# A change to a kernel

A Trainium2 kernel in raw Bass. Each change is traced through the code before it is run; then its result is given, and at the end why.

## The inputs

The reference program's inputs, by name, type and shape:

~~~text
x: float32 [2, 256, 128]
ctx_1024: float32 [2, 512, 128]
mask_BxSxS2_bk1: bool [2, 256, 512]
L0_attn_ln1_g: float32 [128]
L0_attn_ln1_b: float32 [128]
L0_attn_ln_g: float32 [128]
L0_attn_ln_b: float32 [128]
L0_attn_w1_w: float32 [128, 128]
L0_attn_w1_b: float32 [128]
L0_attn_v1_w: float32 [128, 128]
L0_attn_v1_b: float32 [128]
L0_attn_w2_w: float32 [128, 128]
L0_attn_w2_b: float32 [128]
L0_attn_conv_w: float32 [128, 1, 3]
L0_attn_dt_w: float32 [128, 128]
L0_attn_dt_b: float32 [128]
L0_attn_Bp_w: float32 [128, 16]
L0_attn_Bp_b: float32 [16]
L0_attn_Cp_w: float32 [128, 16]
L0_attn_Cp_b: float32 [16]
L0_attn_A_log: float32 [128, 16]
L0_attn_D_p: float32 [128]
L0_attn_ln2_g: float32 [128]
L0_attn_ln2_b: float32 [128]
L0_attn_ff1_w: float32 [128, 384]
L0_attn_ff1_b: float32 [384]
L0_attn_ff2_w: float32 [384, 128]
L0_attn_ff2_b: float32 [128]
L0_xattn_cos: float32 [512, 32]
L0_xattn_sin: float32 [512, 32]
L0_xattn_ln_lat_g: float32 [128]
L0_xattn_ln_lat_b: float32 [128]
L0_xattn_ln_ctx_g: float32 [128]
L0_xattn_ln_ctx_b: float32 [128]
L0_xattn_Wq: float32 [128, 1024]
L0_xattn_Wkv: float32 [128, 2048]
L0_xattn_Wo: float32 [1024, 128]
L0_xattn_bo: float32 [128]
L0_ffn_router_w: float32 [8, 128]
L0_ffn_expert_w1: float32 [8, 512, 128]
L0_ffn_expert_w2: float32 [8, 128, 512]
L1_attn_Wd_q_w: float32 [128, 64]
L1_attn_Wd_q_b: float32 [64]
L1_attn_Wu_q_w: float32 [64, 128]
L1_attn_Wu_q_b: float32 [128]
L1_attn_Wq_r_w: float32 [64, 128]
L1_attn_Wq_r_b: float32 [128]
L1_attn_Wk_r_w: float32 [128, 128]
L1_attn_Wk_r_b: float32 [128]
L1_attn_Wd_kv_w: float32 [128, 64]
L1_attn_Wd_kv_b: float32 [64]
L1_attn_Wu_k_w: float32 [64, 128]
L1_attn_Wu_k_b: float32 [128]
L1_attn_Wu_v_w: float32 [64, 128]
L1_attn_Wu_v_b: float32 [128]
L1_attn_Wo_w: float32 [128, 128]
L1_attn_Wo_b: float32 [128]
L1_xattn_Wq: float32 [128, 16, 8]
L1_xattn_bq: float32 [16, 8]
L1_xattn_Wk: float32 [128, 16, 8]
L1_xattn_bk: float32 [16, 8]
L1_xattn_Wv: float32 [128, 16, 8]
L1_xattn_bv: float32 [16, 8]
L1_xattn_Wo: float32 [16, 8, 128]
L1_xattn_bo: float32 [128]
L1_ffn_gate_w: float32 [32, 128]
L1_ffn_e_bias: float32 [32]
L1_ffn_up_w: float32 [32, 64, 128]
L1_ffn_down_w: float32 [32, 128, 64]
L1_ffn_shared_up_w: float32 [256, 128]
L1_ffn_shared_down_w: float32 [128, 256]
~~~

## The kernel

This version passes the check below. Parts that the changes do not touch are left out, as marked.

~~~python
from contextlib import ExitStack
import numpy as np
from concourse import mybir
P = 128
D = 128
B, T = 2, 256
N = B * T
NJ = N // P
CS = 512
NC_TILES = B * CS // P
STATE = 16
GD = P // STATE
NG = D // GD
H = 16
DH0 = 64
DH = 8
NPAIR = H // 2
HB = H // 2
NB = 2 * B
FF = 3
E0, F0 = 8, 512 // P
E1, I1 = 32, 64
C1 = E1 * I1 // P
# ... lines 24 to 29 stand in the diff
FAR = 3.0e38
VEC = {}
for _name, _width in (
# ... lines 33 to 35 left out
    ("Wu_q_b", 1), ("Wq_r_b", 1), ("Wq_s_b", 1), ("Wu_k_b", 1), ("Wk_r_b", 1), ("Wk_s_b", 1),
    ("bq", 1), ("bk", 1),
):
    VEC[_name] = (sum(w for _, w in VEC.values()), _width)
NVEC = sum(w for _, w in VEC.values())
ROWV = ("ln1_g", "ln1_b", "w2_b", "ff2_b", "bo0", "Wu_v_b", "Wo_b", "bv", "bo1")
NORMS = ("ln1", "ln", "ctx", "ln2", "post0", "lat", "post1", "post2", "post3", "post4", "post5")
def program(nc, a, out):
    f32, bf16, u8 = mybir.dt.float32, mybir.dt.bfloat16, mybir.dt.uint8
    ALU, ACT, AX = mybir.AluOpType, mybir.ActivationFunctionType, mybir.AxisListType
    ctx = ExitStack()
    with ctx:
        def sb(name, shape, dt=f32):
            return ctx.enter_context(nc.sbuf_tensor(name, shape, dt))
        def sem(name):
            return ctx.enter_context(nc.semaphore(name))
        def region(name, words):
            t = sb(name, [P, words])
            def take(at, shape, dt=f32):
                n = int(np.prod(shape[1:])) // {f32: 1, bf16: 2, u8: 4}[dt]
                piece = t[0:shape[0], at:at + n]
# ... lines 57 to 64 left out
        rowv = sb("rowv", [P, len(ROWV), D])
        ident = sb("ident", [P, P])
        w_mix = sb("w_mix", [P, 6, D])
        sel_y = sb("sel_y", [P, NG // 4, 32])
        w_ff = sb("w_ff", [P, 2 * FF, D])
        w_r0 = sb("w_r0", [P, E0])
        w_a1 = sb("w_a1", [P, 2 * 64 + 3 * P])
        w_u1 = sb("w_u1", [P, 3, P])
        rope1 = sb("rope1", [P, 2, T])
        w_x1 = sb("w_x1", [P, 4, D])
# ... lines 75 to 85 left out
        late = region("late", 8192)
        w_up0 = late(0, [P, E0, F0 * P])
        w_dn0 = late(4096, [P, E0, F0, D])
        qs = late(0, [P, H, N], bf16)
        v1 = {L: late(at, [P, nt, (H + 1) * 2 * DH])
# ... lines 91 to 96 stand in the diff
        cmf = late(4096, [E1, 2, N])
        def by_batch(t):
            return t.rearrange("p (b t) -> p b t", b=B)
        def v(name, i=0, rows=P):
            at = VEC[name][0] + i
            return vec[0:rows, at:at + 1]
        def rv4(name):
            return rowv[:, ROWV.index(name):ROWV.index(name) + 1, :].broadcast_to([P, NJ, D])
        x = sb("x", [P, NJ, D])
        x2 = sb("x2", [P, NJ, D])
        resid = sb("resid", [P, NJ, D])
        summed = sb("summed", [P, NJ, D])
        normed = sb("normed", [P, NJ, D])
# ... lines 110 to 114 left out
        xT = sb("xT", [P, N])
        cv = sb("cv", [P, 2, N])
        dtmp = sb("dtmp", [P, 3, N])
        mid = region("mid", 6144)
        x1p = mid(0, [P, B, T + 2])
        xc = mid(516, [P, N])
        gate = mid(1028, [P, N])
        Bn = mid(1540, [P, N])
        Cn = mid(2052, [P, N])
        dl = mid(2564, [P, 2, N])
        dparts = mid(3588, [P, 2, PARTS, N], bf16)
        nA = sb("nA", [P, 2, NG])
        big1, big2 = region("big1", 8192), region("big2", 8192)
        dA = big1(0, [P, 2, N])
        hs = big1(2048, [P, 4, N])
        hC = big1(4096, [P, 8, N])
        ffh = big2(0, [P, FF, N])
        quads = big2(4096, [PARTS * 32, 2, D // 32, N], bf16)
        ctx_r = region("ctx_r", 3 * 1024)
        rope0 = ctx_r(0, [P, 2, CS])
        cxnT = ctx_r(1024, [P, B * CS])
        cx = ctx_r(2048, [P, NC_TILES, D])
# ... lines 137 to 142 stand in the diff
        kt2 = big1(3072, [P, 2, CS])
        qT0 = big1(4096, [P, 2, N])
        ex = big1(5120, [P, 3, 1024])
        v0 = mid(0, [P, 2, NC_TILES, 2, DH0])
        esum = big2(1536, [P, 2, 2 * T])
        etot = big2(2560, [P, 2, 2 * T])
        ones0 = big2(3584, [P, DH0])
        rden = sb("rden", [P, NJ, H])
        aoT = big2(4096, [P, NPAIR, N])
# ... lines 152 to 157 left out
        eh0 = big1(0, [P, 2, F0, N])
        ks = {"a": big2(0, [P, H, N], bf16), "x": big1(0, [P, H, B * CS], bf16)}
        kxf = big2(4096, [P, B * CS])
        kxr = big2(4096 + B * CS, [P, B * CS])
        ex1 = big2(4096, [P, 3, 1024])
        qf = mid(0, [P, 2, N])
        latent = mid(1024, [P, N])
        nm = mid(2048, [HB, 2, T])
        nmp = mid(3072, [HB, 2, PARTS, T], bf16)
        og = mid(3840, [P, H // 4, N])
        mx = {"a": sb("mx_a", [P, NJ, H]), "x": sb("mx_x", [P, NJ, H])}
        ao1 = x2[:, :, :].rearrange("p j (h d) -> p j h d", h=H)
        aoT1 = w_mix[:, 0:NJ, :].rearrange("p a b -> p (a b)")
        mq8 = mid(0, [P, NJ, CS], u8)
        mk8 = mid(512, [P, B, CS // P, T], u8)
        mq = big2(7168, [P, NJ, CS], bf16)
        mk = sel(0, [P, B, CS // P, T], bf16)
        lg1 = late(5120, [P, 4, NJ, E1])
# ... lines 176 to 179 left out
        pr1 = sb("pr1", [P, 2, NJ, 8])
        cmb = sb("cmb", [P, NJ, E1])
# ... lines 182 to 190 stand in the diff
        norm_var = sem("norm_var")
        norm_rstd = sem("norm_rstd")
        norm_out = sem("norm_out")
        consts = sem("consts")
        dve_own, act_own, pool_own = sem("dve_own"), sem("act_own"), sem("pool_own")
        S = {k: sem(k) for k in (
# ... lines 197 to 200 left out
            "yv_done", "mo_ps", "res_ready", "x2_done", "ff_ps", "ff_act", "ff2_ps",
            "cxnT_ps", "cxnT_done",
            "k0_ps", "k0_mul", "k0_done", "q0_ps", "q0_done", "v0_ps", "v0_done", "s0_ps", "e0_exp",
            "e0_clip", "e0_used", "e0_sum", "e0_tot", "o0_ps", "o0_norm", "y0_ps",
            "xT_ps", "xT_done", "r0_ps", "r0_max", "r0_exp", "up0_ps", "up0_act", "dn0_ps",
            "dn0_acc", "stored",
            "cdown_ps", "cdown_done", "qk_ps", "qk_done", "va_ps", "va_done",
# ... lines 208 to 216 stand in the diff
                S[f"{L}_{k}"] = sem(f"{L}_{k}")
        def normed_tiles(name, j=None):
            tiles = [NC_TILES if n == "ctx" else NJ for n in NORMS[:NORMS.index(name) + 1]]
            return sum(tiles) if j is None else sum(tiles[:-1]) + j + 1
        def own(eng, chain):
            count = [0]
            def link(ins):
                count[0] += 1
                ins.then_inc(chain, 1)
                eng.wait_ge(chain, count[0])
            return link
        ORDER = ([(q, i) for two in ((0, 1), (2, 3)) for i in range(2) for q in two]
# ... lines 229 to 260 stand in the diff
            sp.dma_start(rowv[:], a["rowv"].partition_broadcast(P)).then_inc(ld["rowv"], 16)
            sp.dma_start(vec[:], a["vec"]).then_inc(ld["vec"], 16)
            sp.dma_start(ident[:], a["ident"]).then_inc(ld["ident"], 16)
# ... lines 264 to 276 left out
            sp.dma_start(w_u1[:], a["w_u1"]).then_inc(ld["a1"], 16)
# ... lines 278 to 281 left out
            for kind, parts in enumerate(("delta_parts", "dx_parts")):
                for q in (2, 3):
                    for i in range(PARTS):
                        sp.wait_ge(S[parts], i + 1)
                        sp.dma_start(quads[32 * i:32 * i + 32, kind, q, :],
                                     dparts[32 * q:32 * q + 32, kind, i, :]
                                     ).then_inc(S["late_quads"], 16)
            def spread_max(L):
                for k in range(NB):
                    b, h0 = k // 2, HB * (k % 2)
                    for i in range(PARTS):
                        sp.wait_ge(S[f"{L}_nm_done"], PARTS * k + i + 1)
                        sp.dma_start(qs[STACK + i:STACK + i + 1, h0:h0 + HB, b * T:(b + 1) * T],
# ... lines 295 to 316 stand in the diff
            sp.dma_start(sel_e, a["sel_e"]).then_inc(ld["e1"], 16)
            sp.wait_ge(norm_out, normed_tiles(NORMS[-1]))
# ... lines 319 to 321 left out
        def _(pool):
# ... lines 323 to 327 left out
            nc.gpsimd.memset(r1[:], -FAR).then_inc(consts, 1)
            nc.gpsimd.memset(t1[:], -FAR).then_inc(consts, 1)
# ... lines 330 to 335 stand in the diff
                nt = NC_TILES if name == "ctx" else NJ
                pool.wait_ge(norm_var, k + 1)
                link(nc.gpsimd.tensor_scalar(vareps[:, 0:nt], meanvar[:, k, 0:nt, 1], EPS, None,
                                             ALU.add))
# ... lines 340 to 347 left out
            nc.gpsimd.tensor_tensor(resid[:], x[:], rv4("w2_b"), ALU.add).then_inc(S["res_ready"], 1)
# ... lines 349 to 358 left out
            link(nc.gpsimd.tensor_tensor(resid[:], x[:], rv4("ff2_b"), ALU.add))
            nc.gpsimd.tensor_tensor(resid[:], resid[:], x2[:], ALU.add).then_inc(S["res_ready"], 1)
            def rotated0(c, b):
# ... lines 362 to 365 left out
                nc.gpsimd.tensor_tensor(kT0[:, c % 2, b * CS:(b + 1) * CS], kt1[:, n % 2, :],
                                        kt2[:, n % 2, :], ALU.add).then_inc(S["k0_done"], 1)
            for b in range(B):
# ... lines 369 to 373 left out
            nc.gpsimd.tensor_tensor(resid[:], x[:], rv4("bo0"), ALU.add).then_inc(S["res_ready"], 1)
            for n in range(4 * NPAIR):
                c, u = divmod(n, 4)
                b, s = divmod(u, 2)
# ... lines 378 to 381 left out
                nc.gpsimd.tensor_tensor(esum[:, s, :].rearrange("p (r t) -> p r t", r=2),
                                        e[:, :, 0, :], e[:, :, 1, :], ALU.add
                                        ).then_inc(S["e0_sum"], 1)
                if s == 1:
# ... lines 386 to 388 left out
                    nc.gpsimd.tensor_tensor(etot[:, b, :], esum[:, 0, :], esum[:, 1, :], ALU.add
                                            ).then_inc(S["e0_tot"], 1)
                if u < 2 and 2 <= c + 1 < NPAIR or n == 1:
# ... lines 392 to 408 stand in the diff
            root("post4")
            for m in range(1, SH + C1, 2):
# ... lines 411 to 415 left out
        def _(act):
            link = own(act, act_own)
            def to_cols(dst, bank, ready, done, scale=None, bias=None, n=1):
                act.wait_ge(S[ready], n)
                if scale is None:
                    nc.scalar.activation(dst, ps[:, bank, :], ACT.Copy).then_inc(S[done], 1)
                else:
                    nc.scalar.activation(dst, ps[:, bank, :], ACT.Identity, scale=scale,
                                         bias=bias).then_inc(S[done], 1)
# ... lines 425 to 428 left out
            nc.scalar.activation(x1p[:, :, 1:T + 1], ps[:, 1, :].rearrange("p (b t) -> p b t", b=B),
                                 ACT.Identity, bias=v("w1_b")).then_inc(S["x1p_done"], 1)
            act.wait_ge(S["v1_ps"], 1)
            nc.scalar.activation(gate[:], ps[:, 2, :], ACT.Silu, bias=v("v1_b")
# ... lines 433 to 488 left out
            for c in range(NPAIR):
                for u in range(4):
# ... lines 491 to 498 left out
                    if c < NPAIR - 1:
                        for kind in ((), ("q",), ("v0",), ("v1",))[u]:
                            if kind == "q" or c:
                                evac0(c + 1, kind)
            for i in range(2):
                act.wait_ge(S["kx_ps"], i + 1)
                nc.scalar.activation(kxf[:, i * 512:(i + 1) * 512], ps[:, 4 + i, :], ACT.Identity,
                                     bias=v("bk")).then_inc(S["kx_done"], 1)
# ... lines 507 to 516 left out
                                         ).then_inc(S["up0_act"], 1)
            to_cols(xT[:], 0, "xT_ps", "xT_done", n=5)
# ... lines 519 to 532 stand in the diff
                    act.wait_ge(S[f"{L}_s_ps"], n + 1)
                    if n >= 3:
                        act.wait_ge(S[f"{L}_e_used"], n - 2)
                    nc.scalar.activation(ex1[:, n % 3, :].rearrange("p (r n) -> p r n", r=2),
                                         ps[:, 2 * (n % 2):2 * (n % 2) + 2, :], ACT.Exp, scale=scale
# ... lines 538 to 546 stand in the diff
            nc.scalar.activation(lg1[:, 0], ps[:, 1, 0:NJ * E1].rearrange("p (j e) -> p j e", j=NJ),
# ... lines 548 to 559 left out
        def _(dve):
            link = own(dve, dve_own)
            def layernorm(name, src, dst, meanwhile=None):
                k = NORMS.index(name)
# ... lines 564 to 579 left out
            def split(src, parts, rest, done, before=0, op=None, by=None):
                if op is None:
                    nc.vector.tensor_copy(parts[0], src).then_inc(done, 1)
                    dve.wait_ge(done, before + 1)
                    link(nc.vector.tensor_tensor(rest, src, parts[0], ALU.subtract))
                else:
                    nc.vector.tensor_scalar(parts[0], src, by, None, op).then_inc(done, 1)
                    dve.wait_ge(done, before + 1)
                    link(nc.vector.scalar_tensor_tensor(rest, src, by, parts[0], op, ALU.subtract))
                nc.vector.tensor_copy(parts[1], rest).then_inc(done, 1)
                dve.wait_ge(done, before + 2)
                nc.vector.tensor_tensor(parts[2], rest, parts[1], ALU.subtract).then_inc(done, 1)
            def gather_fours(L, fs=range(H // 4)):
                for f in fs:
                    for i in range(PARTS):
                        ins = nc.vector.tensor_copy(fours[32 * i:32 * i + 32, f, :],
                                                    parts1["q" + L][32 * f:32 * f + 32, i, :])
                    ins.then_inc(S[f"{L}_fours"], 1)
# ... lines 598 to 611 left out
            nc.vector.scalar_tensor_tensor(cv3[:, 0], x1p[:, :, 2:T + 2], v("conv", 2), cv3[:, 1],
                                           ALU.mult, ALU.add).then_inc(S["conv_done"], 1)
# ... lines 614 to 637 left out
            for s in range(NG):
# ... lines 639 to 645 left out
                nc.vector.tensor_tensor_scan(hs[:, s % 4, :], dA[:, s % 2, :], dBx, 0.0,
                                             ALU.mult, ALU.add).then_inc(S["scan_done"], 1)
# ... lines 648 to 654 left out
            dve.wait_ge(S["res_ready"], 1)
# ... lines 656 to 674 left out
            def add_and_norm(bank, ready, n, res, name, meanwhile=None):
                dve.wait_ge(S[ready], n)
                dve.wait_ge(S["res_ready"], res)
# ... lines 678 to 680 left out
            def normed0(c, b):
                dve.wait_ge(S["o0_ps"], 2 * c + b + 1)
                dst = aoT[:, c, b * T:(b + 1) * T]
# ... lines 684 to 720 left out
            link(nc.vector.tensor_reduce(den0[:, 0, :], g0[:, 2], AX.X, ALU.add))
# ... lines 722 to 725 left out
            for e in range(E0):
# ... lines 727 to 729 left out
                for j in range(NJ):
                    ins = nc.vector.scalar_tensor_tensor(
                        summed[:, j, :], ps[:, 5 + e % 2, j * D:(j + 1) * D], g0[:, 3, j, e:e + 1],
                        summed[:, j, :] if e else x[:, j, :], ALU.mult, ALU.add)
                ins.then_inc(S["dn0_acc"], 1)
                if e == 0:
                    dve.wait_ge(ld["mask"], 48)
# ... lines 737 to 742 stand in the diff
                    split(kxf, [parts1["kx"][:, i, :] for i in range(3)], kxr, S["x_k_parts"])
            dve.wait_ge(S["dn0_acc"], E0)
            layernorm("post2", summed[:], x)
            def values_of(L):
                return v1[L][:, :, 0:H * 2 * DH].rearrange("p j (h w) -> p j h w", h=H)[:, :, :, 0:DH]
            def rotated(i, banks, biases, dst, done):
                dve.wait_ge(S["qk_ps"], 3 * i + 1)
                cos = rope1[:, 0:1, :].broadcast_to([P, B, T])
                sin = rope1[:, 1:2, :].broadcast_to([P, B, T])
                by_b = lambda t: t.rearrange("p (b t) -> p b t", b=B)
                nc.vector.scalar_tensor_tensor(by_b(dtmp[:, 0, :]), by_b(ps[:, banks[1], :]), v(biases[1]),
                                               cos, ALU.add, ALU.mult)
                dve.wait_ge(S["qk_ps"], 3 * i + 2)
                link(nc.vector.scalar_tensor_tensor(by_b(dtmp[:, 1, :]), by_b(ps[:, banks[2], :]),
                                                    v(biases[2]), sin, ALU.add, ALU.mult))
                dve.wait_ge(S["qk_ps"], 3 * i + 3)
                link(nc.vector.scalar_tensor_tensor(dtmp[:, 2, :], ps[:, banks[0], :], v(biases[0]),
                                                    dtmp[:, 0, :], ALU.add, ALU.add))
                nc.vector.tensor_tensor(dst, dtmp[:, 2, :], dtmp[:, 1, :], ALU.add).then_inc(done, 1)
                dve.wait_ge(done, i + 1)
            dve.wait_ge(S["ones"], 1)
            for i in range(2):
                dve.wait_ge(S["vx_ps"], i + 1)
                nc.vector.tensor_tensor(
                    values_of("x")[:, 4 * i:4 * i + 4],
                    ps[:, 7 - 4 * i, :].rearrange("p (j h d) -> p j h d", j=4, h=H),
                    rv4("bv").rearrange("p j (h d) -> p j h d", h=H), ALU.add
                ).then_inc(S["vx_done"], 1)
# ... lines 771 to 791 stand in the diff
                    nc.vector.tensor_tensor_reduce(ps[:, bank, :], ps[:, bank, :],
                                                   mq[:, 2 * b + q, :], 1.0, -FAR, ALU.add, ALU.max,
                                                   dst).then_inc(S[f"{L}_redmax"], 1)
                else:
# ... lines 796 to 808 stand in the diff
                    dve.wait_ge(S[f"{L}_oT_ps"], g + 1)
                    t = ps[:, 6 + g % 2, :].rearrange("p (j h r) -> p j h r", j=NJ, h=4)
                    rd = rden[:, :, 4 * g:4 * g + 4]
                    link(nc.vector.reciprocal(rd, t[:, :, :, DH]))
                    if factor != 1.0:
                        link(nc.vector.tensor_scalar(rd, rd, factor, None, ALU.mult))
                    for j in range(NJ):
                        ins = nc.vector.tensor_tensor(
                            ao1[:, j, 4 * g:4 * g + 4, :], t[:, j, :, 0:DH],
# ... lines 818 to 831 stand in the diff
                        if b and g:
                            normed_rows(g - 1)
# ... lines 834 to 841 stand in the diff
            dve.wait_ge(S["qk_ps"], 7)
# ... lines 843 to 849 stand in the diff
            link(nc.vector.tensor_scalar(lg1[:, 1], lg1[:, 0], 1.0, None, ALU.add))
            link(nc.vector.reciprocal(lg1[:, 2], lg1[:, 1]))
            dve.wait_ge(ld["e1"], 16 * 6)
            link(nc.vector.tensor_tensor(lg1[:, 3], lg1[:, 2],
                                         eb[:, :].rearrange("p (o e) -> p o e", o=1)
                                         .broadcast_to([P, NJ, E1]), ALU.add))
            sc = lg1[:, 3].rearrange("p j (g i) -> p j g i", i=4)
            best, other = pr1[:, 0], pr1[:, 1]
            link(nc.vector.tensor_tensor(best, sc[:, :, :, 0], sc[:, :, :, 1], ALU.add))
            for i, k in ((0, 2), (0, 3), (1, 2), (1, 3), (2, 3)):
                link(nc.vector.tensor_tensor(other, sc[:, :, :, i], sc[:, :, :, k], ALU.add))
# ... lines 861 to 915 left out
        def _(pe):
            def mm(o, lhsT, rhs, start=True, stop=True, shared=False):
                return nc.tensor.matmul(o, lhsT, rhs, start=start, stop=stop, skip_group_check=shared)
# ... lines 919 to 930 left out
            pe.wait_ge(ld["ident"], 16)
# ... lines 932 to 934 left out
            mm(ps[:, 1, :], w_mix[:, 0, :], xT[:]).then_inc(S["w1_ps"], 1)
            mm(ps[:, 2, :], w_mix[:, 1, :], xT[:]).then_inc(S["v1_ps"], 1)
# ... lines 937 to 940 left out
            mm(ps[:, 3, :], w_mix[:, 2, :], xc[:]).then_inc(S["dt_ps"], 1)
            mm(ps[:, 4, :], w_mix[:, 3, :], xc[:])
            mm(ps[:, 5, :], w_mix[:, 4, :], xc[:]).then_inc(S["BC_ps"], 1)
# ... lines 944 to 955 left out
            def project0(c, step):
# ... lines 957 to 967 left out
                elif step == 2:
                    pe.wait_ge(S["k0_mul"], 2 * (B * c + 1) + 2)
                    mm(ps[:, 6, :], w_x0[:, c, 3, :], xT[:]).then_inc(S["q0_ps"], 1)
# ... lines 971 to 980 left out
            for s, (q, i) in enumerate(ORDER):
# ... lines 982 to 987 left out
                mm(ps[:, s % 2, :], sel_g[:, i, :], quads[:, 0, q, :]).then_inc(S["spread_d"], 1)
# ... lines 989 to 1008 left out
            for c in range(FF):
                mm(ps[:, 1 + c, :], w_ff[:, c, :], xT[:]).then_inc(S["ff_ps"], 1)
# ... lines 1011 to 1014 left out
            def logits0(n):
# ... lines 1016 to 1019 left out
                for k in range(2):
                    for r in range(2):
                        at = b * CS + (2 * s + k) * P
# ... lines 1023 to 1058 left out
            mm(ps[:, 3, :], w_x0[:, 0, 3, :], xT[:]).then_inc(S["q0_ps"], 1)
# ... lines 1060 to 1063 left out
            for n in range(4 * NPAIR):
# ... lines 1065 to 1067 left out
                elif n == 2:
                    pe.wait_ge(S["k0_mul"], 8)
                    mm(ps[:, 6, :], w_x0[:, 1, 3, :], xT[:]).then_inc(S["q0_ps"], 1)
# ... lines 1071 to 1085 left out
            output0(NPAIR - 1).then_inc(S["y0_ps"], 1)
# ... lines 1087 to 1101 left out
            for j in range(NJ):
                ins = mm(ps[:, 4, j * E0:(j + 1) * E0], xT[:, j * P:(j + 1) * P], w_r0[:])
            ins.then_inc(S["r0_ps"], 1)
            def up0(e):
                for c in range(F0):
# ... lines 1107 to 1109 left out
                    mm(ps[:, n % 3, :], w_up0[:, e, c * P:(c + 1) * P], xT[:]
# ... lines 1111 to 1123 left out
            mm(ps[:, 1, :], w_a1[:, 0:128], xT[:]).then_inc(S["cdown_ps"], 1)
            pe.wait_ge(S["vx_done"], 2)
            for i in range(2):
                mm(ps[:, (2, 7)[i], :], w_a1[:, (1 + i) * P:(2 + i) * P], xT[:]
# ... lines 1128 to 1178 stand in the diff
                        pe.wait_ge(S[f"{L}_e_exp"], n - 1)
                    if g % 2 == 0 and k == 0:
                        pe.wait_ge(S[f"{L}_nm_stack{g // 2}"], 16 * PARTS * (b + 1))
                    for r in range(2):
                        bank = 2 * (n % 2) + r
# ... lines 1184 to 1191 stand in the diff
                                         False, i == 1, True)
                    ins.then_inc(S[f"{L}_s_ps"], 1)
                def values(n):
                    b, g, k = n // (4 * nk), n // nk % 4, n % nk
                    i = n // nk
# ... lines 1197 to 1204 stand in the diff
                             ex1[:, n % 3, r * T:(r + 1) * T],
                                 k == 0, k == nk - 1)
                    ins.then_inc(S[f"{L}_e_used"], 1)
                def out_rows(g):
                    if g == 0:
                        pe.wait_ge(S[f"{L}_nm_done"], PARTS * NB)
# ... lines 1211 to 1213 left out
                    for j in range(NJ):
                        ins = nc.tensor.transpose(ps[:, 6 + g % 2, j * P:(j + 1) * P],
# ... lines 1216 to 1245 stand in the diff
                    ins = nc.tensor.transpose(ps[:, 6, j * P:(j + 1) * P],
                                              ao1[:, j, :, :].rearrange("p h d -> p (h d)"), ident[:])
# ... lines 1248 to 1254 left out
            mm(ps[:, 4, :], w_x1[:, 0, :], xT[:]).then_inc(S["qk_ps"], 1)
# ... lines 1256 to 1261 left out
            for j in range(NJ):
                ins = mm(ps[:, 1, j * E1:(j + 1) * E1], xT[:, j * P:(j + 1) * P], w_g1[:])
            ins.then_inc(S["g1_ps"], 1)
            def up1(m):
# ... lines 1266 to 1270 left out
                mm(ps[:, UP1[m % 4], :], w, xT[:]).then_inc(S["up1_ps"], 1)
# ... lines 1272 to 1291 left out
            for c in range(C1 + 1):
                if c < C1:
                    if c >= 2:
                        pe.wait_ge(S["h1_done"], c - 1)
                    mm(ps[:, 5 + c % 2, :], sel_e[:, c, :], cms[:]).then_inc(S["cb_ps"], 1)
# ... lines 1297 to 1331 left out
def _layout(i):
# ... lines 1333 to 1337 left out
    half = np.arange(P) ^ (DH0 // 2)
# ... lines 1339 to 1398 left out
~~~

## The check

Each version is built for the chip and then run in the instruction-level simulator with its race detector on. The run must end, and the outputs must be finite and agree with the reference within bounds. A version can fail by a data race, a semaphore race, a deadlock, NaN or inf, wrong values, a read of memory that it has not written, or a refusal by the build. The simulator fills memory that was never written with NaN and refuses most reads of bytes that still belong to an earlier tile. The race detector takes semaphore waits and drains, with what follows from them, as order. Queue order serves between TensorE's matmuls and transposes, except in the row-tile case below; on another engine it does not order a compute instruction's write after an earlier compute instruction's read, whatever the distance. It also counts as data races, when nothing orders them, two engines on one PSUM bank and 32-partition quadrant, reads included; two matmuls from different row tiles of one tiling mode into one bank and quadrant; and two Pool instructions in which different Q7 cores both read or both write the same 16 partitions, the cores being counted from each operand's start partition. A wait on an engine's compute instruction covers its earlier compute instructions. Most reads of SBUF or PSUM bytes last written under another tensor's name are refused, padding included.

## Change 1, to the kernel above

~~~diff
--- before.py
+++ after.py
@@ -24,6 +24,7 @@
 SH = 256 // P
 PARTS = 3
 STACK = PARTS * PARTS * DH
+ROWS = STACK + PARTS
 EPS = 1e-5
 CLIP = 11.0
 BIG = 2.0 ** 100
@@ -91,6 +92,7 @@
               for L, nt, at in (("x", NC_TILES, 4096), ("a", NJ, 4096 + NC_TILES * (H + 1) * 2 * DH))}
         v1_all = late(4096, [P, (NC_TILES + NJ) * (H + 1) * 2 * DH])
         sel_s = late(7680, [PARTS * 32, 4, P], bf16)
+        sel_k = late(7936, [PARTS * 32, 4, P], bf16)
         rl = late(0, [P, 4, N])
         cms = late(3072, [PARTS * E1, N], bf16)
         cmp_ = late(3328, [E1, PARTS, N], bf16)
@@ -137,6 +139,9 @@
         parts1 = {"qa": ctx_r(0, [P, PARTS, N], bf16), "ka": ctx_r(768, [P, PARTS, N], bf16),
                   "qx": ctx_r(0, [P, PARTS, N], bf16), "kx": ctx_r(1536, [P, PARTS, B * CS], bf16)}
         fours = attn_w(2 * C1 * P, [PARTS * 32, H // 4, N], bf16)
+        fours_k = big2(4096, [PARTS * 32, H // 4, N], bf16)
+        ones_sb = big2(8000, [P, PARTS * H * B * CS // P], bf16)
+        ones_col = sb("ones_col", [P, 1])
         cxT = ctx_r(2048, [P, B * CS])
         kT0 = big1(0, [P, 2, B * CS])
         kt1 = big1(2048, [P, 2, CS])
@@ -182,9 +187,10 @@
         hh = big2(0, [P, C1, N])
         hsh = big1(0, [P, SH, N])
         ps = ctx.enter_context(nc.psum_tensor("ps", [P, 8, 512], f32))
-        SPREADS = B * H // 2
-        scr = {k: nc.dram_tensor(f"parts_{k}", [P, PARTS, w], bf16, kind="Internal").ap()
-               for k, w in (("ka", N), ("kx", B * CS))}
+        SPREADS = {"a": [(kind, b, f) for b in range(B) for f in range(H // 4) for kind in "kq"],
+                   "x": [("q", b, f) for b in range(B) for f in range(H // 4)]}
+        scr_kx = nc.dram_tensor("parts_kx", [P, PARTS, B * CS], bf16, kind="Internal").ap()
+        ones_rows = nc.dram_tensor("ones_rows", [PARTS, H, B * CS], bf16, kind="Internal").ap()
         ld = {k: sem(f"loaded_{k}") for k in (
             "x", "vec", "rowv", "ident", "mix", "sel", "cx", "cxT", "ff", "rope0", "x0", "e0", "a1",
             "x1", "mask", "e1", "sel_s")}
@@ -208,9 +214,10 @@
             "kx_ps", "kx_done", "vx_ps", "vx_done", "mask_done",
             "g1_ps", "g1_exp", "cmb_done", "cmbT_ps", "cms_done", "up1_ps", "relu_done", "cb_ps",
             "h1_done", "sq_even", "sq_odd", "y1_ps", "rope_signed", "ones",
-            "x_scr", "a_scr0", "a_scr1", "a_scr2")}
+            "x_scr", "x_stack", "ones_sb", "ones_rows", "ones_col", "sel_k", "a_k_parts",
+            "x_k_parts", "act_fours")}
         for L in "ax":
-            for k in ("ones", "q_parts", "k_parts", "stack", "fours", "spread_ps", "spread", "smax_ps",
+            for k in ("q_parts", "fours", "spread_ps", "spread", "smax_ps",
                       "redmax", "mT_ps", "nm_done", "nm_stack0", "nm_stack1", "s_ps", "e_exp",
                       "e_used", "o_sb",
                       "oT_ps", "o_norm", "aT_ps", "aT_done", "y_ps"):
@@ -229,32 +236,52 @@
                  + [(q, i) for i in (2, 3) for q in range(4)])
         SUMMED = ((0, 1, 4, 5), (2, 3, 6, 7), (8, 9, 10, 11), (12, 13, 14, 15))
         KEYS = {"a": T, "x": CS}
-        MT_BANK = (4, 7, 7, 7)
-        AHEAD = {"a": 8, "x": 13}
+        AHEAD = {"a": 24, "x": 29}
         def row_steps(L):
             return 2 * HB * KEYS[L] // 512
-        def row_bank(L, m):
-            return 6 + m % 2 if m >= row_steps(L) + AHEAD[L] else m % 4
-        def rows_beside(L, n):
-            m = row_steps(L) + AHEAD[L] + 2 * n
-            return [(i,) + divmod(i, row_steps(L)) for i in (m, m + 1) if i < NB * row_steps(L)]
-        def last_rows(L, n):
-            for _, k, i in rows_beside(L, n):
-                if i == row_steps(L) - 1:
-                    return [k]
-            return []
+        def row_of(L, m):
+            k, i = divmod(m, row_steps(L))
+            return k, i % 2, HB * (k % 2) + i // 2 * (512 // KEYS[L])
+        def first_slots(L):
+            slots = []
+            for m in range(AHEAD[L]):
+                slots.append(("row", m))
+                if m % row_steps(L) == 1 and m > 1:
+                    slots.append(("max", m // row_steps(L) - 1))
+            return slots
+        def later_slots(L, n):
+            m = AHEAD[L] + 2 * n
+            slots = []
+            for i in (m, m + 1):
+                if i % row_steps(L) == 0 and 0 < i <= NB * row_steps(L):
+                    slots.append(("max", i // row_steps(L) - 1))
+                if i < NB * row_steps(L):
+                    slots.append(("row", i))
+            return slots
+        def placed_slots(L):
+            later = [(n, s) for n in range(B * (H // 4) * KEYS[L] // P) for s in later_slots(L, n)]
+            return ([(None, s, i % 4) for i, s in enumerate(first_slots(L))]
+                    + [(n, s, 6 + i % 2) for i, (n, s) in enumerate(later)])
+        def slots_beside(L, n):
+            return [(s, bank) for at, s, bank in placed_slots(L) if at == n]
+        def before_in_bank(L, slot):
+            placed = placed_slots(L)
+            at = [s for _, s, _ in placed].index(slot)
+            same = [s for n, s, bank in placed[:at]
+                    if bank == placed[at][2] and (n is None) == (placed[at][0] is None)]
+            return same[-1] if same else None
         UP1 = (2, 3, 0, 1)
         def hidden(m):
             return hsh[:, m, :] if m < SH else hh[:, m - SH, :]
         block = ctx.enter_context(nc.Block())
-        def stack(eng, L, pieces):
-            for c in pieces:
-                eng.wait_ge(S[f"a_scr{c // PARTS}" if L == "a" else "x_scr"], 16)
-                if DH * c == 64:
-                    eng.wait_ge(S[f"{L}_ones"], 1)
-                eng.dma_start(ks[L][DH * c:DH * c + DH, :, :],
-                              scr["k" + L][:, c // PARTS, :].rearrange("(h d) t -> d h t", d=DH)
-                              ).then_inc(S[f"{L}_stack"], 16)
+        def stack_x(sp, half):
+            heads = slice(HB * half, HB * half + HB)
+            for c in range(PARTS * PARTS):
+                sp.dma_start(ks["x"][DH * c:DH * c + DH, heads, :],
+                             scr_kx[P // 2 * half:P // 2 * half + P // 2, c // PARTS, :]
+                             .rearrange("(h d) t -> d h t", d=DH)).then_inc(S["x_stack"], 16)
+            sp.dma_start(ks["x"][STACK:ROWS, heads, :], ones_rows[:, heads, :]
+                         ).then_inc(S["x_stack"], 16)
         @block.sync
         def _(sp):
             sp.dma_start(x[:], a["x"]).then_inc(ld["x"], 16)
@@ -295,22 +322,23 @@
                                      nmp[:, k % 2, i, :]).then_inc(S[f"{L}_nm_stack{k % 2}"], 16)
             sp.wait_ge(S["cxnT_ps"], 2)
             sp.dma_start(cxT, a["cxT"]).then_inc(ld["cxT"], 16)
+            sp.wait_ge(S["ones_sb"], 1)
+            sp.dma_start(ones_rows.rearrange("i h t -> (i h t)").rearrange("(p t) -> p t", p=P),
+                         ones_sb).then_inc(S["ones_rows"], 16)
+            sp.wait_ge(S["ones_rows"], 16)
             sp.wait_ge(S["y0_ps"], 1)
             sp.dma_start(mq8, a["mq8"]).then_inc(ld["mask"], 16)
             sp.dma_start(mk8, a["mk8"]).then_inc(ld["mask"], 16)
             sp.dma_start(w_up1, a["w_up1"]).then_inc(ld["e1"], 16)
             sp.dma_start(w_dn1, a["w_dn1"]).then_inc(ld["e1"], 16)
             sp.wait_ge(S["x_k_parts"], PARTS)
-            sp.dma_start(scr["kx"], parts1["kx"]).then_inc(S["x_scr"], 16)
+            sp.dma_start(scr_kx, parts1["kx"]).then_inc(S["x_scr"], 16)
+            sp.wait_ge(S["x_scr"], 16)
+            stack_x(sp, 1)
             sp.wait_ge(S["dn0_ps"], E0)
             sp.dma_start(sel_s, a["sel_s"]).then_inc(ld["sel_s"], 16)
-            stack(sp, "x", range(0, 8))
-            for i in range(PARTS):
-                sp.wait_ge(S["a_k_parts"], i + 1)
-                sp.dma_start(scr["ka"][:, i, :], parts1["ka"][:, i, :]
-                             ).then_inc(S[f"a_scr{i}"], 16)
-            stack(sp, "a", range(0, 5))
-            stack(sp, "x", (8,))
+            sp.dma_start(sel_k, a["sel_s"]).then_inc(ld["sel_s"], 16)
+            stack_x(sp, 0)
             spread_max("a")
             spread_max("x")
             sp.wait_ge(S["x_s_ps"], B * (H // 4) * (CS // P))
@@ -330,6 +358,7 @@
             nc.gpsimd.memset(ones0, 1.0).then_inc(consts, 1)
             nc.gpsimd.memset(dA.rearrange("p i (b t) -> p i b t", b=B)[:, :, :, 0:1], 0.0
                              ).then_inc(consts, 1)
+            nc.gpsimd.memset(ones_sb, 1.0).then_inc(S["ones_sb"], 1)
             pool.wait_ge(consts, 8)
             def root(name):
                 k = NORMS.index(name)
@@ -392,17 +421,11 @@
                     rotated0(c + 1, u)
             root("post1")
             link(nc.gpsimd.memset(sel1, -FAR))
-            pool.wait_ge(S["y0_ps"], 1)
-            nc.gpsimd.memset(ks["a"][64:P, :, :], 1.0).then_inc(S["a_ones"], 1)
-            pool.wait_ge(S["a_ones"], 1)
             pool.wait_ge(S["dn0_ps"], E0)
             nc.gpsimd.memset(v1_all, 1.0).then_inc(S["ones"], 1)
             root("post2")
             pool.wait_ge(norm_out, normed_tiles("post2"))
             nc.gpsimd.tensor_tensor(resid[:], x[:], rv4("Wo_b"), ALU.add).then_inc(S["res_ready"], 1)
-            pool.wait_ge(S["res_ready"], 4)
-            nc.gpsimd.memset(ks["x"][64:P, :, :], 1.0).then_inc(S["x_ones"], 1)
-            pool.wait_ge(S["x_ones"], 1)
             root("post3")
             pool.wait_ge(norm_out, normed_tiles("post3"))
             nc.gpsimd.tensor_tensor(resid[:], x[:], rv4("bo1"), ALU.add).then_inc(S["res_ready"], 1)
@@ -519,14 +542,29 @@
             act.wait_ge(S["cdown_ps"], 1)
             nc.scalar.activation(latent, ps[:, 1, :], ACT.Identity, bias=v("Wd_b")
                                  ).then_inc(S["cdown_done"], 1)
+            def gather_fours(name, f, dst):
+                for i in range(PARTS):
+                    ins = nc.scalar.activation(dst[32 * i:32 * i + 32, f, :],
+                                               parts1[name][32 * f:32 * f + 32, i, :], ACT.Copy)
+                ins.then_inc(S["act_fours"], 1)
             def attend(L):
-                for n in range(SPREADS):
-                    b, h = divmod(2 * n, H)
+                for n, (kind, b, f) in enumerate(SPREADS[L]):
+                    if L == "x" and 1 <= n < H // 4:
+                        gather_fours("qx", n, fours)
                     act.wait_ge(S[f"{L}_spread_ps"], n + 1)
-                    nc.scalar.activation(
-                        qs[:, h:h + 2, b * T:(b + 1) * T],
-                        ps[:, 5 + n % 2, :].rearrange("p (h t) -> p h t", h=2), ACT.Copy
-                    ).then_inc(S[f"{L}_spread"], 1)
+                    bank = 4 + 2 * (n % 2)
+                    four = ps[:, bank:bank + 2, :].rearrange("p a (h t) -> p (a h) t", h=2)
+                    to = (slice(4 * f, 4 * f + 4), slice(b * T, (b + 1) * T))
+                    if kind == "q":
+                        nc.scalar.activation(qs[(slice(0, P),) + to], four, ACT.Copy
+                                             ).then_inc(S[f"{L}_spread"], 1)
+                    else:
+                        nc.scalar.activation(ks["a"][(slice(0, ROWS),) + to], four[0:ROWS],
+                                             ACT.Identity, bias=ones_col[0:ROWS, :]
+                                             ).then_inc(S[f"{L}_spread"], 1)
+                    if L == "a" and n == 0:
+                        for f in (2, 3):
+                            gather_fours("ka", f, fours_k)
                 nk = KEYS[L] // P
                 scale = 1.0 / float(np.sqrt(np.float32(H + 64 + 64))) if L == "a" else 1.0
                 for n in range(B * (H // 4) * nk):
@@ -538,9 +576,19 @@
                                          ).then_inc(S[f"{L}_e_exp"], 1)
                 act.wait_ge(S[f"{L}_aT_ps"], 1)
                 nc.scalar.activation(aoT1[:], ps[:, 6, :], ACT.Copy).then_inc(S[f"{L}_aT_done"], 1)
-            stack(act, "a", range(5, 9))
+            act.wait_ge(ld["sel_s"], 32)
+            by_parts = lambda t: t[:, :, 0:STACK].rearrange("p h (a i d) -> p h a i d", a=PARTS, i=PARTS)
+            for i in range(PARTS):
+                ins = nc.scalar.activation(by_parts(sel_k)[:, :, i], by_parts(sel_s)[:, :, :, i],
+                                           ACT.Copy)
+            ins.then_inc(S["sel_k"], 1)
+            act.wait_ge(S["a_k_parts"], PARTS)
+            for f in (0, 1):
+                gather_fours("ka", f, fours_k)
+            act.wait_ge(S["ones_col"], 1)
             attend("a")
             to_cols(xT[:], 0, "xT_ps", "xT_done", n=6)
+            act.wait_ge(S["x_q_parts"], PARTS)
             attend("x")
             to_cols(xT[:], 0, "xT_ps", "xT_done", n=7)
             act.wait_ge(S["g1_ps"], 1)
@@ -737,6 +785,9 @@
                     nc.vector.tensor_scalar(mq[:], mq8[:], -BIG, None, ALU.mult
                                             ).then_inc(S["mask_done"], 1)
                     nc.vector.tensor_copy(mk[:], mk8[:]).then_inc(S["mask_done"], 1)
+                    dve.wait_ge(ld["ident"], 16)
+                    nc.vector.tensor_reduce(ones_col[:], ident[:, STACK:ROWS], AX.X, ALU.add
+                                            ).then_inc(S["ones_col"], 1)
                 if e == 1:
                     dve.wait_ge(S["kx_done"], 2)
                     dve.wait_ge(S["vx_ps"], 2)
@@ -771,21 +822,19 @@
             dve.wait_ge(ld["a1"], 48)
             rotated(0, (1, 2, 7), ("Wu_k_b", "Wk_r_b", "Wk_s_b"), qf[:, 1, :], S["qk_done"])
             split(qf[:, 1, :], [parts1["ka"][:, i, :] for i in range(3)], cv[:, 1, :], S["a_k_parts"])
-            rotated(1, (3, 4, 5), ("Wu_q_b", "Wq_r_b", "Wq_s_b"), qf[:, 0, :], S["qk_done"])
+            rotated(1, (3, 0, 6), ("Wu_q_b", "Wq_r_b", "Wq_s_b"), qf[:, 0, :], S["qk_done"])
             split(qf[:, 0, :], [parts1["qa"][:, i, :] for i in range(3)], cv[:, 0, :], S["a_q_parts"])
             dve.wait_ge(S["a_q_parts"], PARTS)
             gather_fours("a", (0,))
             dve.wait_ge(S["va_ps"], 1)
             nc.vector.tensor_tensor(
-                values_of("a"), ps[:, 6, :].rearrange("p (j h d) -> p j h d", j=NJ, h=H),
+                values_of("a"), ps[:, 2, :].rearrange("p (j h d) -> p j h d", j=NJ, h=H),
                 rv4("Wu_v_b").rearrange("p j (h d) -> p j h d", h=H), ALU.add
             ).then_inc(S["va_done"], 1)
             gather_fours("a", (1, 2, 3))
-            def row_max(L, m, k, i):
+            def row_max(L, m, bank):
+                k, q, h = row_of(L, m)
                 heads, b = 512 // KEYS[L], k // 2
-                q, h = divmod(i * heads, HB)
-                h += HB * (k % 2)
-                bank = row_bank(L, m)
                 dve.wait_ge(S[f"{L}_smax_ps"], m + 1)
                 dst = mx[L][:, 2 * b + q, h:h + heads]
                 if L == "x":
@@ -796,13 +845,19 @@
                     nc.vector.tensor_reduce(
                         dst, ps[:, bank, :].rearrange("p (h k) -> p h k", h=heads), AX.X, ALU.max
                     ).then_inc(S[f"{L}_redmax"], 1)
-            def minus_max(L, k):
+            def minus_max(L, k, bank):
                 m = k % 2
                 dve.wait_ge(S[f"{L}_mT_ps"], k + 1)
                 if k >= 2:
                     dve.wait_ge(S[f"{L}_nm_stack{m}"], 16 * PARTS * (k // 2))
-                split(ps[0:HB, MT_BANK[k], 0:T], [nmp[:, m, i, :] for i in range(3)],
+                split(ps[0:HB, bank, 0:T], [nmp[:, m, i, :] for i in range(3)],
                       nm[:, m, :], S[f"{L}_nm_done"], PARTS * k, ALU.mult, -1.0)
+            def empty_slot(L, slot, bank):
+                kind, i = slot
+                if kind == "row":
+                    row_max(L, i, bank)
+                else:
+                    minus_max(L, i, bank)
             def attend(L, factor):
                 nk = KEYS[L] // P
                 def normed_rows(g):
@@ -818,14 +873,11 @@
                             rden[:, j, 4 * g:4 * g + 4].rearrange("p (h o) -> p h o", o=1)
                             .broadcast_to([P, 4, DH]), ALU.mult)
                     ins.then_inc(S[f"{L}_o_norm"], 1)
-                for m in range(row_steps(L) + AHEAD[L]):
-                    k, i = divmod(m, row_steps(L))
-                    row_max(L, m, k, i)
-                    if i == row_steps(L) - 1:
-                        minus_max(L, k)
+                for slot, bank in slots_beside(L, None):
+                    empty_slot(L, slot, bank)
                 for n in range(B * 4 * nk):
-                    for m, k, i in rows_beside(L, n):
-                        row_max(L, m, k, i)
+                    for slot, bank in slots_beside(L, n):
+                        empty_slot(L, slot, bank)
                     if n % nk == nk - 1:
                         i = n // nk
                         b, g = divmod(i, H // 4)
@@ -834,8 +886,6 @@
                         dve.wait_ge(S[f"{L}_e_used"], n + 1)
                         nc.vector.tensor_copy(og[:, g, b * T:(b + 1) * T], ps[:, 4 + i % 2, 0:T]
                                               ).then_inc(S[f"{L}_o_sb"], 1)
-                    for k in last_rows(L, n):
-                        minus_max(L, k)
                 normed_rows(H // 4 - 1)
             attend("a", 1.0)
             add_and_norm(7, "a_y_ps", 1, 4, "post3")
@@ -843,7 +893,7 @@
             split(ps[:, 4, :], [parts1["qx"][:, i, :] for i in range(3)], cv[:, 0, :], S["x_q_parts"],
                   0, ALU.add, v("bq"))
             dve.wait_ge(S["x_q_parts"], PARTS)
-            gather_fours("x")
+            gather_fours("x", (0,))
             attend("x", 1.0 / float(np.sqrt(np.float32(DH))))
             add_and_norm(7, "x_y_ps", 1, 5, "post4")
             dve.wait_ge(S["g1_exp"], 1)
@@ -1128,51 +1178,68 @@
                    ).then_inc(S["qk_ps"], 1)
             pe.wait_ge(S["cdown_done"], 1)
             mm(ps[:, 1, :], w_u1[64:128, 0, :], latent[64:128, :]).then_inc(S["qk_ps"], 1)
-            for i in (1, 2, 0):
-                mm(ps[:, 3 + i, :], w_u1[0:64, i, :], latent[0:64, :]).then_inc(S["qk_ps"], 1)
+            for bank, i in ((0, 1), (6, 2), (3, 0)):
+                mm(ps[:, bank, :], w_u1[0:64, i, :], latent[0:64, :]).then_inc(S["qk_ps"], 1)
+            pe.wait_ge(S["qk_done"], 1)
             for j in range(NJ):
-                ins = mm(ps[:, 6, j * D:(j + 1) * D], latent[64:128, j * P:(j + 1) * P],
+                ins = mm(ps[:, 2, j * D:(j + 1) * D], latent[64:128, j * P:(j + 1) * P],
                          w_u1[64:128, 1, :])
             ins.then_inc(S["va_ps"], 1)
+            pe.wait_ge(S["sel_k"], 1)
             def attend(L):
                 heads, nk = 512 // KEYS[L], KEYS[L] // P
-                heads_per_spread = 2 // heads
-                pe.wait_ge(ld["sel_s"], 16)
+                pe.wait_ge(ld["sel_s"], 32)
                 def spread(n):
-                    b, h = divmod(2 * n, H)
-                    pe.wait_ge(S[f"{L}_fours"], h // 4 + 1)
-                    if L == "a" and n == 1:
-                        pe.wait_ge(S["va_done"], 1)
+                    kind, b, f = SPREADS[L][n]
+                    if kind == "k":
+                        pe.wait_ge(S["act_fours"], f + 1)
+                    elif L == "x" and f:
+                        pe.wait_ge(S["act_fours"], H // 4 + f)
+                    else:
+                        pe.wait_ge(S[f"{L}_fours"], f + 1)
                     if n >= 2:
                         pe.wait_ge(S[f"{L}_spread"], n - 1)
-                    for r in range(2):
-                        ins = mm(ps[:, 5 + n % 2, r * T:(r + 1) * T], sel_s[:, h % 4 + r, :],
-                                 fours[:, h // 4, b * T:(b + 1) * T])
+                    for r in range(4):
+                        dst = ps[:, 4 + 2 * (n % 2) + r // 2, r % 2 * T:(r % 2 + 1) * T]
+                        if kind == "q":
+                            ins = mm(dst, sel_s[:, r, :], fours[:, f, b * T:(b + 1) * T])
+                        else:
+                            ins = mm(dst[0:ROWS], sel_k[:, r, 0:ROWS], fours_k[:, f, b * T:(b + 1) * T])
                     ins.then_inc(S[f"{L}_spread_ps"], 1)
-                def rows(m, k, i):
+                def spreads_after(m):
+                    if L == "a":
+                        return range(4) if m < 0 else [4 + m // 2] if m % 2 and 4 + m // 2 < 16 else []
+                    return range(2) if m < 0 else [2 + m // 4] if m % 4 == 1 and 2 + m // 4 < 8 else []
+                def bank_free(slot):
+                    before = before_in_bank(L, slot)
+                    if before and before[0] == "row":
+                        pe.wait_ge(S[f"{L}_redmax"], before[1] + 1)
+                    elif before:
+                        pe.wait_ge(S[f"{L}_nm_done"], PARTS * before[1] + 2)
+                def rows(m, bank):
+                    k, q, h0 = row_of(L, m)
                     b = k // 2
-                    q, h0 = divmod(i * heads, HB)
-                    h0 += HB * (k % 2)
                     j = 2 * b + q
-                    bank = row_bank(L, m)
-                    if m >= 4:
-                        pe.wait_ge(S[f"{L}_redmax"], m - (1 if bank >= 6 else 3))
-                    if bank == 7:
-                        pe.wait_ge(S[f"{L}_nm_done"], PARTS * (k - 1) + 2)
-                    if i < HB // heads:
-                        pe.wait_ge(S[f"{L}_spread"], (b * H + h0) // 2 + 1)
+                    pe.wait_ge(S[f"{L}_spread"], SPREADS[L].index(("q", b, h0 // 4)) + 1)
                     for h in range(heads):
                         ins = mm(ps[:, bank, h * KEYS[L]:(h + 1) * KEYS[L]],
-                                 qs[:, h0 + h, j * P:(j + 1) * P],
-                                 ks[L][:, h0 + h, b * KEYS[L]:(b + 1) * KEYS[L]])
+                                 qs[0:ROWS, h0 + h, j * P:(j + 1) * P],
+                                 ks[L][0:ROWS, h0 + h, b * KEYS[L]:(b + 1) * KEYS[L]])
                     ins.then_inc(S[f"{L}_smax_ps"], 1)
-                def max_cols(k):
+                def max_cols(k, bank):
                     b, h0 = k // 2, HB * (k % 2)
                     pe.wait_ge(S[f"{L}_redmax"], (k + 1) * row_steps(L))
                     for q in range(2):
-                        ins = nc.tensor.transpose(ps[0:HB, MT_BANK[k], q * P:(q + 1) * P],
+                        ins = nc.tensor.transpose(ps[0:HB, bank, q * P:(q + 1) * P],
                                                   mx[L][:, 2 * b + q, h0:h0 + HB], ident[:])
                     ins.then_inc(S[f"{L}_mT_ps"], 1)
+                def fill_slot(slot, bank):
+                    kind, i = slot
+                    bank_free(slot)
+                    if kind == "row":
+                        rows(i, bank)
+                    else:
+                        max_cols(i, bank)
                 def logits(n):
                     b, g, k = n // (4 * nk), n // nk % 4, n % nk
                     if n >= 2:
@@ -1184,8 +1251,8 @@
                         for i in range(2):
                             h = 4 * g + 2 * r + i
                             ins = mm(ps[:, bank, i * T:(i + 1) * T],
-                                     ks[L][:, h, b * KEYS[L] + k * P:b * KEYS[L] + (k + 1) * P],
-                                     qs[:, h, b * T:(b + 1) * T], L == "a" or i == 0, L == "a", L == "x")
+                                     ks[L][0:ROWS, h, b * KEYS[L] + k * P:b * KEYS[L] + (k + 1) * P],
+                                     qs[0:ROWS, h, b * T:(b + 1) * T], L == "a" or i == 0, L == "a", L == "x")
                         if L == "x":
                             for i in range(2):
                                 ins = mm(ps[:, bank, i * T:(i + 1) * T], neg_i[:], mk[:, b, k, :],
@@ -1197,8 +1264,6 @@
                     pe.wait_ge(S[f"{L}_e_exp"], n + 1)
                     if k == 0 and i >= 2:
                         pe.wait_ge(S[f"{L}_o_sb"], i - 1)
-                    if n == 0:
-                        pe.wait_ge(S[f"{L}_nm_done"], PARTS)
                     for r in range(4):
                         ins = mm(ps[32 * r:32 * r + 32, 4 + i % 2, 0:T],
                                  v1[L][:, b * nk + k, 2 * DH * (4 * g + r):2 * DH * (4 * g + r) + 32],
@@ -1216,30 +1281,28 @@
                                                   og[:, g, j * P:(j + 1) * P], ident[:])
                     ins.then_inc(S[f"{L}_oT_ps"], 1)
                 total = B * 4 * nk
-                for n in range(2):
+                for n in spreads_after(-1):
                     spread(n)
-                pe.wait_ge(S[f"{L}_stack"], 16 * PARTS * PARTS)
-                for m in range(row_steps(L) + AHEAD[L]):
-                    k, i = divmod(m, row_steps(L))
-                    rows(m, k, i)
-                    n, more = divmod(m + 1, heads_per_spread)
-                    if not more and n + 1 < SPREADS:
-                        spread(n + 1)
-                    if i == row_steps(L) - 1:
-                        max_cols(k)
-                pe.wait_ge(S[f"{L}_redmax"], row_steps(L) + AHEAD[L])
-                pe.wait_ge(S[f"{L}_spread"], SPREADS)
+                if L == "x":
+                    pe.wait_ge(S["x_stack"], 2 * 16 * (PARTS * PARTS + 1))
+                for slot, bank in slots_beside(L, None):
+                    if L == "a" and slot == ("row", 2):
+                        pe.wait_ge(S["va_done"], 1)
+                    fill_slot(slot, bank)
+                    if slot[0] == "row":
+                        for n in spreads_after(slot[1]):
+                            spread(n)
+                pe.wait_ge(S[f"{L}_redmax"], AHEAD[L])
+                pe.wait_ge(S[f"{L}_spread"], len(SPREADS[L]))
                 logits(0)
                 for n in range(total):
                     if n + 1 < total:
                         logits(n + 1)
-                    for m, k, i in rows_beside(L, n):
-                        rows(m, k, i)
+                    for slot, bank in slots_beside(L, n):
+                        fill_slot(slot, bank)
                     if n % nk == 1 and n // nk > H // 4:
                         out_rows(n // nk - H // 4 - 1)
                     values(n)
-                    for k in last_rows(L, n):
-                        max_cols(k)
                 out_rows(H // 4 - 1)
                 pe.wait_ge(S[f"{L}_o_norm"], 4)
                 for j in range(NJ):
~~~

### Trace

1. The hunks, in order.
- `ROWS` = 72+3 = 75. `sel_k` at `late` 7936.
- `fours_k` at `big2` 4096, `ones_sb` at `big2` 8000, and a new tensor `ones_col`.
- `SPREADS` becomes lists. DRAM `scr_kx` and `ones_rows` replace `scr`.
- Semaphores `ones_sb`, `ones_rows`, `ones_col`, `sel_k`, `act_fours` are added. `stack`, `ones` per L and `a_scr*` are removed.
- `AHEAD` is 24/29, with slot helpers for rows and maxima over banks 0-3, then 6/7.
- `stack` becomes `stack_x`. SP stores `ones_sb` to `ones_rows`, and loads `sel_k`.
- Pool gains one memset and loses two.
- ACT gathers fours, permutes `sel_k` and evacuates two-bank spreads.
- DVE reduces `ident` into `ones_col`. The q rotation uses banks 3, 0, 6 and the values use bank 2.
- PE follows the same banks, with new spread, row and max code.

2. Layout of `late`. `v1["x"]` takes 8·17·16 = 2176 words, 4096..6272, and `v1["a"]` 1088 words, to 7360. `sel_s` is 4·128/2 = 256 words, 7680..7936, and `sel_k` is 7936..8192. Could `w_dn0` (4096..8192) still be in use? SP waits `dn0_ps` at `E0` before both loads, which closes it.

3. `fours_k`: 4·512/2 = 1024 words at `big2` 4096..5120, over `kxf`. ACT writes it after `act.wait_ge(S["a_k_parts"], PARTS)`. The DVE split of `kxf` precedes that split on DVE, and a wait covers earlier instructions, so the old reads are done. `ex1` covers the same words later. ACT's first Exp waits `s_ps`, whose matmuls follow every spread on PE. Ordered.

4. K spread. The count of `act_fours` goes 1, 2 (f = 0, 1), then 3, 4 after ACT evacuates spread 0. PE issues spreads 0..3: k0, q0, k1, q1, needing `act_fours` 1 and 2. Spread 4 is k2 and needs 3, which depends only on `spread_ps` 1. For "x" the counts needed are 5, 6, 7, and ACT makes them before spreads 1, 2, 3. No cycle shows here.

5. Row 72..74 of k. `ones_col` is the sum of `ident[:, 72:75]`: 1 on partitions 72, 73, 74 and 0 elsewhere. `bias=ones_col[0:ROWS, :]` adds it, so those rows become 1 if the selector columns there are 0. The host data for `sel_s` is left out. ACT waits `S["ones_col"]` at 1, which closes the new operand's first read. A bias of [75,1] with a PSUM source is legal.

6. Banks at entry. Is bank 6 still being read by `rotated(1, (3, 0, 6), ...)` when spread 1 writes banks 6 and 7? Spread 1 waits `a_fours` 1, raised after the q split on DVE. Bank 2, written by the values matmuls, was read by `rotated(0, ...)`, and `pe.wait_ge(S["qk_done"], 1)` orders that. Row 2 in bank 2 waits `va_done`. Banks 0 and 3 were read before `a_q_parts`, and row 0 waits the q spread. All hold.

7. Slots for "a": `row_steps` = 2·8·256/512 = 8 and AHEAD 24. Row 9 is followed by max 0, row 17 by max 1. Slot indices: rows 0..9 are 0..9, max 0 is 10 (bank 2), row 10 is 11 (bank 3). Row 10's predecessor in its bank is slot 7, row 7, so it waits `redmax` 8. Row 12, slot 13, has bank 1 and predecessor row 9. Row 13, slot 14, has bank 2 and predecessor max 0, waiting `nm_done` 2, which covers both PSUM reads of the split (the third reads `rest` in SBUF). Later n = 0: max 2, row 24, row 25. DVE walks the same list, so no mismatch appears. Last: max 3 falls at m = 32, n = 4, and n runs to 15.

8. `stack_x(sp, 1)` writes heads 8..15 of `ks["x"]`, words 4096..8192 of `big1`. `eh0` ends at 4096, and `qT0` and `ex` are finished by `y0_ps`. The second half waits `dn0_ps`, after all readers of `eh0`. Stack count: 2·(9+1)·16 = 320, equal to PE's wait.

9. `ones_sb` size: 3·16·1024/128 = 384 bf16, 192 words, `big2` 8000..8192. Who else holds these words? `mq` is 7168..8192. DVE writes it after `ld["mask"]` 48, and SP issues two of the loads it counts, `mq8` and `mk8`, after `sp.wait_ge(S["ones_rows"], 16)`. That overlap is ordered.

10. `aoT = big2(4096, [P, NPAIR, N])` has 8·512 = 4096 words, 4096..8192. Column c = 7 is 7680..8192, and its batch 1 half, 7936..8192, contains all of `ones_sb`. DVE writes it through `dst = aoT[:, c, b * T:(b + 1) * T]` for c = 7, b = 1. The DMA `sp.dma_start(ones_rows..., ones_sb).then_inc(S["ones_rows"], 16)` reads the same words.

11. Is the read ordered before that write? The semaphore `ones_rows` is new, so no unchanged line can wait on it, and the diff shows one waiter, SP itself. What SP then does is `sp.wait_ge(S["y0_ps"], 1)`, and only afterwards the mask loads. `y0_ps` is raised by `output0(NPAIR - 1)`, which consumes `aoT` column 7. So everything SP signals after the ones DMA comes later than the DVE write, and cannot order it. The body of `normed0` is partly left out, but its waits can only be on older semaphores. `ld["cxT"]` belongs to a DMA issued before this one, and DMA completions are not FIFO per issuing engine (the Trainium skill, DMA: Bandwidth & Descriptors), so it covers nothing here. The `ones_sb` semaphore covers the memset, not the store. The pair is a write after a read with nothing between.

12. The consequence in values would be small in practice, because the DMA starts long before the last pair of heads. The detector, however, goes by waits and not by distance.

13. Weighing. The bank changes, selector permutation and slot lists close. The `aoT` column 7 write against the `ones_sb` store is unordered on every schedule, since the only waiter of `ones_rows` sits upstream of a wait on `y0_ps`. It is met in the first attention, before any new spread. The forecast is a data race in SBUF.

Verdict before the run: it fails with a data race (chance of passing: 12 in 100).

### Result

The version failed with a data race.

~~~text
RaceCondition: Single-core race (core 0)
WRITE(big2) without proper synchronization with prior op READ(big2) that updates ones_rows to 16, but this WRITE only waited on ones_rows >= 0. The prior op is SDMA packets on HWDGE queue of SP (qSPDynamicHW) engines 0,1,2,3,4,5,6,7,8,9,10,11,12,13,14,15 (#35 on engine 0).
Prior Instruction I-101 :  SP DMACopy wait:S[ones_sb]>=1 out=[dt.bfloat16@ones_rows_set:[[384, 128], [1, 384]]] in=[dt.bfloat16@big2_set+16000:[[16384, 128], [1, 384]]] queue=qSPDynamicHW mode=Copy oob_is_err=True cce_op=AluOpType.bypass single_packet=False ant_dge_precooked=True  update:S[ones_rows]+=16
Current Instruction I-1661 : DVE Reciprocal wait:S[o0_ps]>=16 out=[dt.float32@big2_set+7936:[[8192, 128], [1, 256]]] in=[dt.float32@ps_set+2816:[[4096, 128], [1, 256]]]  update:S[dve_own]++1
~~~

## Trying a fix

Steps 10 and 11 found this. The READ is I-101, the store of `ones_sb` from byte 16000, word 8000; the WRITE is I-1661, DVE's Reciprocal into 256 words from 7936 after `o0_ps` 16, so c = 7, b = 1. DVE needs `ones_rows` at 16 there.

~~~diff
--- before.py
+++ after.py
@@ -729,4 +729,6 @@
             def normed0(c, b):
                 dve.wait_ge(S["o0_ps"], 2 * c + b + 1)
+                if c == NPAIR - 1 and b == B - 1:
+                    dve.wait_ge(S["ones_rows"], 16)
                 dst = aoT[:, c, b * T:(b + 1) * T]
                 link(nc.vector.reciprocal(dst, ps[:, 4 + b, T:2 * T]))
~~~

The wait puts the full completion of the store before the first write to words 7936..8192, and through SP's wait on `ones_sb` it orders the memset too. SP issues the store after `cxnT_ps` 2 and before it waits `y0_ps`, so no cycle appears. No count or space changes. The remaining risk is a second fault in the new spreads, slots or selector permutation, which this early race hid. Chance of passing: 73 in 100.

The patched version passed the check.

The pass confirms that DVE's new wait on `ones_rows` orders the store before the write; the patched version was not run on a chip. The first cause says "byte 16000", but the message has `dt.bfloat16@big2_set+16000`: element 16000, word 8000, byte 32000. The patch cures the fault, and `if c == NPAIR - 1 and b == B - 1:` confines the wait to the overlapping half column. It gives up DVE's freedom to write there while the store is pending. A separate tensor for `ones_sb` would also do, space permitting.

## Why change 1 failed

The rule is the race detector's: a compute engine that overwrites all the bytes a DMA issued by SP reads must have a wait that descends from the DMA's completion, or from that of a later DMA whose writes follow those reads on every ring that the first DMA used. The Trainium skill's page on DMA agrees that only the full completion semaphore shows that a DMA is done. Before the change no store read these words, so `normed0` needed no such wait. The bytes really overlap, so a late store would read attention values instead of ones. The store stands far earlier in the program, so damage on a chip is unlikely, but this was not tested on one.

The trace in hindsight. The forecast was right, by the real cause. Steps 10 and 11 decided it, and they hold. Recounted and holding as well: 192 words for `ones_sb`, 320 for `x_stack`, row 13 waiting `nm_done` 2, max 3 at n = 4. Step 13 says that the selector permutation closes, though no step had traced it. Step 5 left the host data of `sel_s` open and step 11 the body of `normed0`. The message settles the second; the patched version, which keeps the change's selector code and passed, settles the first for the simulator.

To carry over. When a change parks a new buffer in a shared region and a DMA reads it, list every view over those words up to its last column, and for each later writer find what orders it: a wait that descends from that DMA's completion semaphore, or from that of a later DMA whose writes follow its reads on every ring it used, is enough.
